# Gated graph layers with layer norm and top-2 mixture-of-experts feed-forward

A Trainium2 kernel in raw Bass, and a series of changes to it. Each change is traced through the code, then its result is given.

Phase 1 runs `LAYERS` gated graph layers over pairs of batches: for every slot the tensor engine aggregates neighbours and computes the gates, ScalarE applies Sigmoid and Tanh and writes high parts of operands, VectorE updates the state and subtracts to get the low parts, and GpSimd applies layer norms and folds the normalised tokens into `zsum`. At the end of phase 1 the tensor engine turns `zsum`, and for the last two batches `xbuf` with `rstd_last` and `mean_rstd`, into column sums in PSUM, which VectorE collects in `sumT`. Phase 2 multiplies `sumT` by the router weights, picks `TOP_K` experts for each batch, gathers their weights by DMA and runs the two expert products, the residual and a last norm. Each engine has its own instruction stream, and named semaphores such as `consts_ready`, `sums_done`, `last_step` and `dve_step` order the streams.

## The inputs

The reference program's inputs, by name, type and shape:

~~~text
x: float32 [8, 1024, 128]
adj: float32 [8, 1024, 1024]
nodemask: float32 [8, 1024]
L0_gnn_weight: float32 [5, 128, 128]
L0_gnn_w_ih: float32 [384, 128]
L0_gnn_w_hh: float32 [384, 128]
L0_gnn_b_ih: float32 [384]
L0_gnn_b_hh: float32 [384]
L0_ffn_Wr: float32 [128, 8]
L0_ffn_br: float32 [8]
L0_ffn_W1: float32 [8, 128, 256]
L0_ffn_b1: float32 [8, 256]
L0_ffn_W2: float32 [8, 256, 128]
L0_ffn_b2: float32 [8, 128]
L0_ffn_gamma: float32 [128]
L0_ffn_beta: float32 [128]
~~~

## The kernel

This version passes the check below. Parts that the changes do not touch are left out, as marked.

~~~python
from contextlib import ExitStack
import concourse.bass as bass
from concourse import mybir
ALU = mybir.AluOpType
ACT = mybir.ActivationFunctionType
F32 = mybir.dt.float32
F32R = mybir.dt.float32r
U8 = mybir.dt.uint8
U32 = mybir.dt.uint32
AX_X = mybir.AxisListType.X
P = 128
LN_EPS = 1e-5
TOP_K = 2
CAPACITY_FACTOR = 1.25
def exact(ap):
    return ap.bitcast(F32)
def build_gnn_ffn(nc, x, adj, nodemask, gnn_w, w_ih, w_hh, b_ih, b_hh, Wr, br, W1, b1, W2, b2, gamma, beta, out):
    B, N, D = x.shape
    LAYERS = gnn_w.shape[0]
    E, _, F = W1.shape
    KB = N // P
    HW = N // 2
    HK = KB // 2
    G = 3 * D
    PAIRS = B // 2
    SLOTS = 4
    S_PAIR = SLOTS * LAYERS
    LAST = LAYERS - 1
    CHUNKS = 2 * KB
    FB = F // P
    UNITS = 2 * TOP_K * FB
    CAPACITY = float(-(-B * N * 5 // (4 * E)))
    assert D == P and HW == 512 and CHUNKS == SLOTS * (LAYERS - 1) and FB == 2 and UNITS == 8 and PAIRS >= 2
    wc_dram = nc.dram_tensor("wc_dram", [LAYERS, P, 2 * G], F32, kind="Internal").ap()
    x1_dram = nc.dram_tensor("x1_dram", [B, N, D], F32, kind="Internal").ap()
    z_dram = nc.dram_tensor("z_dram", [B, N, D], F32, kind="Internal").ap()
    def batch(t, b):
        return t.rearrange("b (k p) d -> b p k d", p=P)[b]
    adj_rows = adj.rearrange("b i j -> (b i) j")
    with ExitStack() as whole:
        def alloc_in(stack, space):
            return lambda name, shape, dt=F32: stack.enter_context(space(name, shape, dt))
        def sem_in(stack):
            return lambda name: stack.enter_context(nc.semaphore(name))
        sb = alloc_in(whole, nc.sbuf_tensor)
        sem = sem_in(whole)
        ident = sb("ident", [P, P])
        zsum = sb("zsum", [P, B, D])
        neg_half = sb("neg_half", [P, KB])
        ones, minus_ones = sb("ones", [P, P]), sb("minus_ones", [P, P])
        iota_e = sb("iota_e", [B, E])
        xbuf = [sb(f"xbuf{n}", [P, KB, D]) for n in range(2)]
        xn = [sb(f"xn{n}", [P, KB, D]) for n in range(2)]
        mv2 = [sb(f"mv2_{n}", [P, KB, 2]) for n in range(2)]
        rstd_last = [sb(f"rstd_last{n}", [P, KB]) for n in range(2)]
        mean_rstd = [sb(f"mean_rstd{n}", [P, KB]) for n in range(2)]
        sumT = sb("sumT", [P, B])
        Wr_sb, br_row = sb("Wr_sb", [P, E]), sb("br_row", [1, E])
        b1_sb, b2_sb = sb("b1_sb", [E, F]), sb("b2_sb", [E, D])
        gb_row = sb("gb_row", [1, 2, D])
        params_loaded, wr_scaled = sem("params_loaded"), sem("wr_scaled")
        ident_zero, ident_ready, consts_ready = sem("ident_zero"), sem("ident_ready"), sem("consts_ready")
        waits_passed = sem("waits_passed")
        def detach(eng):
# ... lines 65 to 76 left out
        def inverse_deviation(pool, mv, rstd, stats_sem, stats_count, step_sem, step, done_sem):
            pool.wait_ge(stats_sem, stats_count)
            detach(pool)
            blocks = mv.shape[1]
            nc.gpsimd.tensor_scalar(rstd[:, 0:blocks], mv[:, :, 1], LN_EPS, None, ALU.add).then_inc(step_sem, 1)
            pool.wait_ge(step_sem, step)
            nc.gpsimd.tensor_tensor(rstd[:, 0:blocks], rstd[:, 0:blocks], neg_half[:, 0:blocks], ALU.pow).then_inc(done_sem, 1)
        def norm_apply(pool, blocks, src, dst, mv, rstd, stats_sem, stats_count, step_sem, step, done_sem):
            pool.wait_ge(stats_sem, stats_count)
            detach(pool)
            nc.gpsimd.tensor_scalar(rstd[:, 0:blocks], mv[:, :, 1], LN_EPS, None, ALU.add).then_inc(step_sem, 1)
            pool.wait_ge(step_sem, step)
            nc.gpsimd.tensor_tensor(rstd[:, 0:blocks], rstd[:, 0:blocks], neg_half[:, 0:blocks], ALU.pow).then_inc(step_sem, 1)
            pool.wait_ge(step_sem, step + 1)
            detach(pool)
            for k in range(blocks):
                ins = nc.gpsimd.tensor_scalar(dst[:, k, :], src[:, k, :], mv[:, k, 0:1], rstd[:, k:k + 1],
                                              ALU.subtract, ALU.mult)
            ins.then_inc(done_sem, 1)
        with ExitStack() as phase1:
# ... lines 97 to 132 left out
            with ExitStack() as stage0:
# ... lines 134 to 159 left out
                def _(act):
# ... lines 161 to 166 left out
                    for n in range(LAYERS):
                        act.wait_ge(wc_done, n + 1)
                        nc.scalar.activation(wc_split[n][:, 0:G], ps_wc[n % 2][:], ACT.Copy).then_inc(hi_done, 1)
                        act.wait_ge(wc_lo_done, n + 1)
                        if n == 0:
                            nc.scalar.activation(w_cur[1][:], w_cur[0][:], ACT.Copy).then_inc(w_cur_loaded[1], 16)
                            act.sem_inc(w_cur_loaded[0], 16)
                        act.dma_start(wc_dram[n], exact(wc_split[n])).then_inc(wc_stored, 16)
                @block.gpsimd
                def _(pool):
                    nc.gpsimd.memset(ident[:], 0.0).then_inc(ident_zero, 1)
                    nc.gpsimd.memset(neg_half[:], -0.5).then_inc(consts_ready, 1)
                    nc.gpsimd.memset(ones[:], 1.0).then_inc(consts_ready, 1)
                    nc.gpsimd.memset(minus_ones[:], -1.0).then_inc(consts_ready, 1)
                    nc.gpsimd.iota(iota_e[:], pattern=[[1, E]], base=0, channel_multiplier=0,
                                   allow_small_or_imprecise_dtypes=True).then_inc(consts_ready, 1)
                    pool.wait_ge(ident_zero, 1)
                    nc.gpsimd.affine_select(out=ident[:], in_=ident[:], compare_op=ALU.not_equal, fill=1.0, base=0,
                                            pattern=[[-1, P]], channel_multiplier=1).then_inc(ident_ready, 1)
                    pool.wait_ge(consts_ready, 4)
                    inverse_deviation(pool, mv1[0], rstd_first, stats_done, 1, norm_step, 1, norm_step)
                    norm_apply(pool, KB, xn[1], xn[1], mv1[1], rstd, stats_done, 2, norm_step, 3, ln1_done[1])
                    pool.wait_ge(ln1_done[1], 1)
                @block.tensor
                def _(pe):
                    pe.wait_ge(ident_ready, 1)
                    pe.wait_ge(w_loaded, 48)
# ... lines 194 to 205 left out
                    for n in range(LAYERS):
                        if n >= 2:
                            pe.wait_ge(wc_lo_done, n - 1)
                        nc.tensor.matmul(ps_wc[n % 2][:], w_T[:, n, :], w_ihT[:], start=True, stop=True).then_inc(wc_done, 1)
                @block.vector
                def _(dve):
# ... lines 212 to 243 left out
            with ExitStack() as stage1:
# ... lines 245 to 264 left out
                def half(h):
                    return slice(h * HW, (h + 1) * HW)
                def hblocks(h):
                    return slice(h * HK, (h + 1) * HK)
                def flat(ap):
# ... lines 270 to 273 left out
                def _(sp):
# ... lines 275 to 281 left out
                    def pair(p, last):
                        if not last:
                            chunk(p, 0, 2)
                            chunk(p, 0, 3)
                        if not last:
                            for lane in range(2):
                                sp.wait_ge(hT_ready[lane], 2 * LAYERS * p + 2)
                                detach(sp)
                                sp.wait_ge(nat_ready, S_PAIR * p + 2 + 2 * lane)
                                sp.dma_start(xn[lane][:], batch(x, 2 * p + 2 + lane)).then_inc(xn_loaded[lane], 16)
                        weights(0, 1, S_PAIR * p + 2)
                        with sp.Fori(1, LAST) as l:
                            if not last:
                                chunk(p, l, 0)
                                chunk(p, l, 1)
                            weights(1, l, S_PAIR * p + SLOTS * l)
                            if not last:
                                chunk(p, l, 2)
                                chunk(p, l, 3)
                            weights(0, l + 1, S_PAIR * p + SLOTS * l + 2)
                        if not last:
                            chunk(p, LAST, 0)
                            chunk(p, LAST, 1)
                        weights(1, LAST, S_PAIR * p + SLOTS * LAST)
                        if not last:
                            weights(0, 0, S_PAIR * p + SLOTS * LAST + 2)
                            weights(1, 0, S_PAIR * (p + 1))
# ... lines 309 to 319 left out
                    for lane in range(2):
                        sp.wait_ge(x1_done, 4 * (PAIRS - 1) + 2 * lane + 2)
                        sp.dma_start(batch(x1_dram, B - 2 + lane), xbuf[lane][:]).then_inc(x_last_stored, 16)
                    sp.wait_ge(x_last_stored, 32)
                @block.gpsimd
                def _(pool):
                    def norm_out(p, lane, number):
                        b = 2 * p + lane
                        pool.wait_ge(x1_done, 2 * b + 2)
                        detach(pool)
                        pool.dma_start(batch(x1_dram, b), xbuf[lane][:]).then_inc(x1z_stored, 16)
                        norm_apply(pool, KB, xbuf[lane], z_nat, mv2[lane], rstd, stats_done, number + 1,
                                   norm_step, 2 * number + 1, ln2_done)
                        pool.wait_ge(ln2_done, b + 1)
                        detach(pool)
                        pool.dma_start(batch(z_dram, b), z_nat[:]).then_inc(x1z_stored, 16)
                        nc.gpsimd.tensor_tensor(z_fold[:], z_nat[:, 0:HK, :], z_nat[:, HK:KB, :], ALU.add).then_inc(fold_step, 1)
                        pool.wait_ge(fold_step, 3 * b + 1)
                        nc.gpsimd.tensor_tensor(z_fold[:, 0:2, :], z_fold[:, 0:2, :], z_fold[:, 2:4, :], ALU.add).then_inc(fold_step, 1)
                        pool.wait_ge(fold_step, 3 * b + 2)
                        nc.gpsimd.tensor_tensor(zsum[:, b, :], z_fold[:, 0, :], z_fold[:, 1, :], ALU.add).then_inc(fold_step, 1)
                        pool.wait_ge(x1z_stored, 32 * b + 32)
                        pool.wait_ge(fold_step, 3 * b + 3)
                        pool.dma_start(xbuf[lane][:], batch(x, b + 2)).then_inc(xbuf_loaded[lane], 16)
                    pool.wait_ge(first_loaded[(CHUNKS - 1) % 6], 16 * ((CHUNKS - 1) // 6 + 1))
                    for lane in range(2):
                        pool.dma_start(xbuf[lane][:], batch(x, lane)).then_inc(xbuf_loaded[lane], 16)
                    with pool.Fori(0, PAIRS - 1) as p:
                        for lane in range(2):
# ... lines 349 to 354 left out
                    pool.wait_ge(params_loaded, 96)
                    nc.gpsimd.tensor_scalar(Wr_sb[:], Wr_sb[:], 1.0 / N, None, ALU.mult).then_inc(wr_scaled, 1)
                    for n in range(4):
                        lane, h = n // 2, n % 2
# ... lines 359 to 361 left out
                        nc.gpsimd.tensor_tensor(mean_rstd[lane][:, hblocks(h)], mv2[lane][:, hblocks(h), 0],
                                                rstd_last[lane][:, hblocks(h)], ALU.mult).then_inc(last_step, 1)
                @block.tensor
                def _(pe):
# ... lines 366 to 369 left out
                    def state_to_tokens(s, q):
                        lane, h = before(q)
                        pe.wait_ge(h_done, s)
                        for k in range(HK):
                            tr = nc.tensor.transpose(ps_t[h][:, k * P:(k + 1) * P],
                                                     hT[lane][:, h * HW + k * P:h * HW + (k + 1) * P], ident[:])
                        tr.then_inc(trans_done, 1)
                    def aggregate(lane, h, nat_count):
                        for k in range(KB):
# ... lines 379 to 382 left out
                            for part in (nat_hi, nat_lo):
                                mm = nc.tensor.matmul(ps_agg[h][:], part[lane][:, k, :], a_mat[lane][:, k, half(h)],
                                                      start=(k == 0 and part is nat_hi), stop=(k == KB - 1 and part is nat_lo))
                        mm.then_inc(agg_done, 1)
                    def gates(s, t, q, first, between):
                        lane, h = q // 2, q % 2
# ... lines 389 to 415 left out
                    def slot(p, l, q, edge="", last=False):
                        t = LAYERS * p + l
                        s = SLOTS * t + q
                        h = q % 2
                        very_first = edge == "head" and isinstance(p, int) and p == 0 and q == 0
                        def turn_result():
                            if very_first:
                                return
                            if not (isinstance(p, int) and p == 0 and edge == "head") and not (edge == "tail" and q == 3 and last):
                                pe.wait_ge(nat_ready, s + 2)
                            if edge == "head":
                                if q == 0:
                                    pe.wait_ge(hT_ready[0], 2 * t + 2)
                                else:
                                    pe.wait_ge(hT_ready[1], 2 * t + q)
                            if edge == "tail" and q == 3:
                                if last:
                                    pe.wait_ge(x1_done, 4 * p + 1)
                                else:
                                    pe.wait_ge(hT_ready[0], 2 * t + 3)
                            state_to_tokens(s, q)
                        if last and edge == "tail" and q == 3:
                            gates(s, t, q, False, lambda: None)
                            turn_result()
                        else:
                            gates(s, t, q, very_first, turn_result)
                        if edge == "head" and q < 2:
                            if not (isinstance(p, int) and p == 0):
                                pe.wait_ge(x1_done, 4 * p - 1 + q)
                            pe.wait_ge(ln1_done[1], p + 1)
                            x_to_features(1, h)
                            if q == 0:
                                if isinstance(p, int) and p == 0:
                                    pe.wait_ge(a_compared, CHUNKS)
                                else:
                                    pe.wait_ge(a_act[1], 2 * p)
                                    pe.wait_ge(a_dve[1], 2 * p)
                        if edge == "tail" and q >= 2 and not last:
                            pe.wait_ge(x1_done, 4 * p - 1 + q)
                            pe.wait_ge(ln1_done[0], p + 2)
                            x_to_features(0, h)
                            if q == 2:
                                pe.wait_ge(a_act[0], 2 * p + 2)
                                pe.wait_ge(a_dve[0], 2 * p + 2)
                        if not (edge == "tail" and q >= 2 and last):
                            aggregate(1 - q // 2, h, s + 3 if h == 0 else None)
                    def pair(p, last):
                        slot(p, 0, 2, "head")
                        slot(p, 0, 3, "")
                        with pe.Fori(1, LAST) as l:
                            for q in range(SLOTS):
                                slot(p, l, q)
                        for q in range(SLOTS):
                            slot(p, LAST, q, "tail", last)
                    pe.wait_ge(ln1_done[0], 1)
                    for h in range(2):
                        x_to_features(0, h)
                    pe.wait_ge(a_compared, KB)
                    aggregate(0, 0, 1)
                    aggregate(0, 1, None)
                    slot(0, 0, 0, "head")
                    slot(0, 0, 1, "head")
                    with pe.Fori(0, PAIRS - 1) as p:
                        pair(p, False)
                        slot(p + 1, 0, 0, "head")
                        slot(p + 1, 0, 1, "head")
                    pair(PAIRS - 1, True)
                    pe.wait_ge(fold_step, 3 * (B - 2))
                    pe.wait_ge(consts_ready, 4)
                    for b in range(B - 2):
                        mm = nc.tensor.matmul(ps_agg[1][:, b:b + 1], zsum[:, b, :], ones[:, 0:1], start=True, stop=True)
                    mm.then_inc(sums_done, 1)
                    pe.wait_ge(x1_done, 4 * PAIRS - 2)
                    state_to_tokens(S_PAIR * PAIRS, 0)
                    for lane in range(2):
                        col = B * lane
                        for k in range(KB):
                            if k % HK == 0:
                                pe.wait_ge(last_step, 3 * (2 * lane + k // HK) + 3)
                            nc.tensor.matmul(ps_agg[0][:, col:col + 1], xbuf[lane][:, k, :], rstd_last[lane][:, k:k + 1],
                                             start=(k == 0), stop=(k == KB - 1))
                        for h in range(2):
                            mm = nc.tensor.matmul(ps_agg[0][:, col + 1:col + 1 + HK], minus_ones[:], mean_rstd[lane][:, hblocks(h)],
                                                  start=(h == 0), stop=(h == 1))
                        mm.then_inc(sums_done, 1)
                @block.scalar
                def _(act):
                    def new_x_tokens(lane, h):
                        nc.scalar.activation(nat_hi[lane][:, hblocks(h), :], xn[lane][:, hblocks(h), :],
                                             ACT.Copy).then_inc(nat_hi_done, 1)
                    def new_x_features(lane, h, number):
                        act.wait_ge(xt_done, number + 1)
                        nc.scalar.activation(hT[lane][:, half(h)], ps_t[h][:], ACT.Copy).then_inc(hT_hi_done[lane], 1)
                        nc.scalar.activation(hT_hi[lane][:, half(h)], ps_t[h][:], ACT.Copy).then_inc(hT_hi_done[lane], 1)
                    def slot(p, l, q, edge="", last=False):
                        t = LAYERS * p + l
                        s = SLOTS * t + q
                        lane, h = q // 2, q % 2
                        before_lane, before_h = before(q)
                        at_start = isinstance(p, int) and p == 0 and edge == "head"
                        if not (edge == "tail" and q == 3 and last):
                            act.wait_ge(agg_done, s + 2)
                            nc.scalar.activation(agg_hi[1 - h][:], ps_agg[1 - h][:], ACT.Copy).then_inc(agg_hi_done, 1)
                        act.wait_ge(r_mm, s + 1)
                        nc.scalar.activation(cand[h][:], ps_r[:], ACT.Sigmoid, bias=bias_rz[:, 0:1]).then_inc(r_act, 1)
                        if not (at_start and q == 0):
                            new_batch = (edge == "tail" and q >= 1) or (edge == "head" and q == 0)
                            if not (new_batch and last):
                                act.wait_ge(trans_done, s)
                                if new_batch:
                                    if q == 0:
                                        act.wait_ge(ln1_done[1], p + 1)
                                    else:
                                        act.wait_ge(ln1_done[before_lane], p + 2)
                                    new_x_tokens(before_lane, before_h)
                                else:
                                    nc.scalar.activation(flat(nat_hi[before_lane][:, hblocks(before_h), :]), ps_t[before_h][:],
                                                         ACT.Copy).then_inc(nat_hi_done, 1)
                        act.wait_ge(pre_done, s + 1)
                        nc.scalar.activation(cand[h][:], cand[h][:], ACT.Tanh, bias=bias_ih[:, 2:3]).then_inc(n_act, 1)
                        act.wait_ge(z_mm, s + 1)
                        nc.scalar.activation(gate_z[h][:], ps_z[:], ACT.Sigmoid, bias=bias_rz[:, 1:2]).then_inc(z_act, 1)
                        if edge == "head" and q < 2:
                            new_x_features(1, h, 4 * p + 2 + h)
                        if edge == "tail" and q >= 2 and not last:
                            new_x_features(0, h, 4 * p + 4 + h)
                        if edge == "tail" and not last:
                            act.wait_ge(a_compared, CHUNKS * (p + 1) + (lane + 1) * KB)
                            act.wait_ge(agg_done, 4 * t + 2 * lane + 2)
                            nc.scalar.activation(a_mat[lane][:, 4 * h:4 * h + 2, :], a_next[:, KB * lane + 4 * h:KB * lane + 4 * h + 2, :],
                                                 ACT.Copy).then_inc(a_act[lane], 1)
                        if edge != "tail":
                            act.wait_ge(h_done, s + 1)
                            nc.scalar.activation(hT_hi[lane][:, half(h)], hT[lane][:, half(h)], ACT.Copy).then_inc(hT_hi_done[lane], 2)
                    def pair(p, last):
                        slot(p, 0, 2)
                        slot(p, 0, 3)
                        with act.Fori(1, LAST) as l:
                            for q in range(SLOTS):
                                slot(p, l, q)
                        for q in range(SLOTS):
                            slot(p, LAST, q, "tail", last)
# ... lines 558 to 565 left out
                    act.wait_ge(agg_done, 1)
                    nc.scalar.activation(agg_hi[0][:], ps_agg[0][:], ACT.Copy).then_inc(agg_hi_done, 1)
                    slot(0, 0, 0, "head")
                    slot(0, 0, 1, "head")
# ... lines 570 to 575 left out
                def _(dve):
                    def new_x_tokens(lane, h):
                        nc.vector.tensor_tensor(nat_lo[lane][:, hblocks(h), :], xn[lane][:, hblocks(h), :],
                                                exact(nat_hi[lane][:, hblocks(h), :]), ALU.subtract).then_inc(nat_ready, 1)
                    def new_x_features(lane, h, n):
                        dve.wait_ge(hT_hi_done[lane], 2 * n + 2)
# ... lines 582 to 667 left out
                    def pair(p, last):
                        slot(p, 0, 2, "", last)
                        slot(p, 0, 3, "", last)
                        with dve.Fori(1, LAST) as l:
                            for q in range(SLOTS):
                                slot(p, l, q, "", last)
                        for q in range(SLOTS):
                            slot(p, LAST, q, "tail", last)
# ... lines 676 to 680 left out
                    for c in range(KB, CHUNKS):
# ... lines 682 to 685 left out
                        if c == KB + 3:
                            dve.wait_ge(agg_hi_done, 1)
                            nc.vector.tensor_tensor(agg_lo[0][:], ps_agg[0][:], exact(agg_hi[0][:]), ALU.subtract).then_inc(agg_split, 1)
                    for h in range(2):
                        dve.wait_ge(nat_hi_done, h + 3)
                        new_x_tokens(1, h)
                    slot(0, 0, 0, "head")
                    slot(0, 0, 1, "head")
                    with dve.Fori(0, PAIRS - 1) as p:
                        pair(p, False)
                        slot(p + 1, 0, 0, "head")
                        slot(p + 1, 0, 1, "head")
                    pair(PAIRS - 1, True)
                    half_stats(1)
                    half_stats(2)
                    dve.wait_ge(trans_done, S_PAIR * PAIRS)
                    final_state(PAIRS - 1, 1, 1)
                    half_stats(3)
                    dve.wait_ge(sums_done, 1)
                    nc.vector.tensor_copy(sumT[:, 0:B - 2], ps_agg[1][:, 0:B - 2]).then_inc(sums_copied, 1)
                    dve.wait_ge(sums_done, 3)
                    nc.vector.tensor_reduce(sumT[:, B - 2:B], ps_agg[0][:, 0:2 * B].rearrange("p (l c) -> p l c", c=B)[:, :, 0:HK + 1],
                                            AX_X, ALU.add).then_inc(sums_copied, 1)
        with ExitStack() as phase2:
            sb, ps, sem = alloc_in(phase2, nc.sbuf_tensor), alloc_in(phase2, nc.psum_tensor), sem_in(phase2)
            C = B * TOP_K
            w_raw = [sb(f"w_raw{i}", [P, TOP_K, 2 * F]) for i in range(2)]
            w_hi = [sb(f"w_hi{i}", [P, TOP_K, 2 * F], F32R) for i in range(2)]
            w_lo = [sb(f"w_lo{i}", [P, TOP_K, 2 * F], F32R) for i in range(2)]
            z_in = [sb(f"z_in{i}", [P, KB, D]) for i in range(2)]
            z_res = [sb(f"z_res{i}", [P, KB, D]) for i in range(2)]
            x_res = [sb(f"x_res{i}", [P, KB, D]) for i in range(2)]
            zT_hi, zT_lo = sb("zT_hi", [P, N], F32R), sb("zT_lo", [P, N], F32R)
            act_out = [sb(f"act_out{i}", [P, HW]) for i in range(4)]
            g_hi = [sb(f"g_hi{i}", [P, HW], F32R) for i in range(4)]
            g_lo = [sb(f"g_lo{i}", [P, HW], F32R) for i in range(4)]
            yT = [sb(f"yT{h}", [P, HW]) for h in range(2)]
            res = [sb(f"res{h}", [P, HK, D]) for h in range(2)]
            stat6b = sb("stat6b", [P, HK, 6])
            mvb = [sb(f"mvb{h}", [P, HK, 2]) for h in range(2)]
            rstdb = [sb(f"rstdb{h}", [P, HK]) for h in range(2)]
            b1_sel = sb("b1_sel", [P, FB, C])
            b2_mix = sb("b2_mix", [P, B])
# ... lines 729 to 741 left out
            warm = sb("warm", [1, 1])
            pe_step, act_step, dve_step = (sem(n) for n in ("pe_step", "act_step", "dve_step"))
            z_last_done = [sem(f"z_last_done{n}") for n in range(2)]
            z_last_stored = sem("z_last_stored")
# ... lines 746 to 770 left out
            def half(h):
                return slice(h * HW, (h + 1) * HW)
            def hblocks(h):
                return slice(h * HK, (h + 1) * HK)
            LAST_BATCH = (B // 2 - 1, 1)
            def steps(eng, step):
# ... lines 777 to 783 left out
                with eng.Fori(0, B // 2 - 1) as i:
                    round_((i, 1))
                    round_((i + 1, 0))
                round_(LAST_BATCH, True)
            @block.sync
            def _(sp):
                def gather(bt):
                    i, parity = bt
                    for k in range(TOP_K):
                        e = sp.value_load(expert_row[0:1, bass.ds(k * B + number(bt), 1)], min_val=0, max_val=E - 1)
                        sp.dma_start(w_raw[parity][:, k, 0:F], W1[e]).then_inc(w_raw_loaded[parity], 16)
                        sp.dma_start(w_raw[parity][:, k, F:2 * F].rearrange("p (c d) -> p c d", d=D),
                                     W2.rearrange("e (c p) d -> e p c d", p=P)[e]).then_inc(w_raw_loaded[parity], 16)
# ... lines 797 to 804 left out
                def store(bt, h):
                    sp.wait_ge(out_step, 4 * (2 * number(bt) + h) + 4)
                    sp.dma_start(batch(out, number(bt))[:, hblocks(h), :], res[h][:]).then_inc(out_stored[h], 16)
                def residuals(bt):
                    parity = bt[1]
                    sp.dma_start(z_res[parity][:], batch(z_dram, number(bt) + 2)).then_inc(z_res_loaded[parity], 16)
                    sp.dma_start(x_res[parity][:], batch(x1_dram, number(bt) + 2)).then_inc(x_res_loaded[parity], 16)
                for i in range(2):
                    sp.dma_start(z_in[i][:], batch(z_dram, i)).then_inc(z_in_loaded[i], 16)
                for i in range(2):
                    sp.dma_start(z_res[i][:], batch(z_dram, i)).then_inc(z_res_loaded[i], 16)
                    sp.dma_start(x_res[i][:], batch(x1_dram, i)).then_inc(x_res_loaded[i], 16)
                for h in range(2):
                    sp.sem_inc(out_stored[h], 16)
                sp.wait_ge(dve_step, 14)
                gather((0, 0))
                gather((0, 1))
                for n in (1, 0):
                    sp.wait_ge(z_last_done[n], 1)
                    sp.dma_start(batch(z_dram, B - 2 + n), xn[n][:]).then_inc(z_last_stored, 16)
                refill((0, 0))
                refill((0, 1))
                sp.wait_ge(z_last_stored, 32)
                with sp.Fori(0, B // 2 - 2) as i:
                    for parity in range(2):
                        store((i, parity), 0)
                        refill((i + 1, parity))
# ... lines 832 to 839 left out
                for h in range(2):
                    sp.wait_ge(out_stored[h], 16 * B + 16)
            @block.gpsimd
            def _(pool):
                def split_first_weights(bt):
                    parity = bt[1]
                    for k in range(TOP_K):
                        pool.wait_ge(w_hi_done, 2 * number(bt) + k + 1)
                        nc.gpsimd.tensor_tensor(w_lo[parity][:, k, 0:F], w_raw[parity][:, k, 0:F], exact(w_hi[parity][:, k, 0:F]),
                                                ALU.subtract).then_inc(w1_split, 1)
                def finish(bt, h):
                    i, parity = bt
                    n = 2 * number(bt) + h
                    shape = [P, HK, D]
                    x_half = x_res[parity][:, hblocks(h), :]
                    inverse_deviation(pool, mvb[h], rstdb[h], res_stats, n + 1, out_step, 4 * n + 1, rstd_done)
                    pool.wait_ge(x_res_loaded[parity], 16 * i + 16)
                    nc.gpsimd.tensor_tensor(x_half, x_half, beta_all[:].unsqueeze(1).to_broadcast(shape), ALU.add).then_inc(out_step, 1)
                    pool.wait_ge(out_normed, n + 1)
                    nc.gpsimd.tensor_tensor(res[h][:], res[h][:], gamma_all[:].unsqueeze(1).to_broadcast(shape), ALU.mult).then_inc(out_step, 1)
                    pool.wait_ge(out_step, 4 * n + 3)
                    nc.gpsimd.tensor_tensor(res[h][:], res[h][:], x_half, ALU.add).then_inc(out_step, 1)
                for k in range(KB):
                    ins = nc.gpsimd.tensor_scalar(xn[0][:, k, :], xbuf[0][:, k, :], mv2[0][:, k, 0:1], rstd_last[0][:, k:k + 1],
                                                  ALU.subtract, ALU.mult)
                ins.then_inc(z_last_done[0], 1)
# ... lines 866 to 876 left out
            def _(pe):
                def tokens_to_features(bt, h):
                    n = 2 * number(bt) + h
                    pe.wait_ge(z_in_loaded[bt[1]], 16 * bt[0] + 16)
                    if not (isinstance(n, int) and n == 0):
                        pe.wait_ge(zt_split, n)
                    for k in range(HK):
                        tr = nc.tensor.transpose(ps_zt[:, k * P:(k + 1) * P], z_in[bt[1]][:, h * HK + k, :], ident[:])
                    tr.then_inc(zt_done, 1)
                def features_to_tokens(bt, h):
                    n = 2 * number(bt) + h
                    pe.wait_ge(y_copied, n + 1)
                    if not (isinstance(n, int) and n == 0):
                        pe.wait_ge(res_added, n)
                    for k in range(HK):
                        tr = nc.tensor.transpose(ps_yt[:, k * P:(k + 1) * P], yT[h][:, k * P:(k + 1) * P], ident[:])
                    tr.then_inc(yt_done, 1)
                def first_product(bt, u):
                    h, k, f = u // 4, u // 2 % 2, u % 2
                    if u % 4 == 0:
                        pe.wait_ge(zt_split, 2 * number(bt) + h + 1)
                    if u in (0, 2):
                        pe.wait_ge(w1_split, 2 * number(bt) + k + 1)
                    w_h, w_l = (w[bt[1]][:, k, f * P:(f + 1) * P] for w in (w_hi, w_lo))
                    z_h, z_l = zT_hi[:, half(h)], zT_lo[:, half(h)]
                    nc.tensor.matmul(ps_l1[u % 4][:], w_h, z_h, start=True, stop=False)
                    nc.tensor.matmul(ps_l1[u % 4][:], w_h, z_l, start=False, stop=False)
                    nc.tensor.matmul(ps_l1[u % 4][:], w_l, z_h, start=False, stop=True).then_inc(l1_done, 1)
                def second_product(bt, u):
                    h, k, f = u // 4, u // 2 % 2, u % 2
# ... lines 907 to 911 left out
                    nc.tensor.matmul(ps_y[h][:], w_h, g_lo[u % 4][:], start=False, stop=False)
                    mm = nc.tensor.matmul(ps_y[h][:], w_l, g_hi[u % 4][:], start=False, stop=(u % 4 == 3))
                    if u % 4 == 3:
                        mm.then_inc(y_mm, 1)
                def step(bt, u, last):
                    if not (last and u + 3 >= UNITS):
# ... lines 918 to 920 left out
                        features_to_tokens(previous(bt), 1)
                    if u == 2 and not last:
                        tokens_to_features(following(bt), 0)
                    if u == 5:
                        features_to_tokens(bt, 0)
                    if u == 6 and not last:
                        tokens_to_features(following(bt), 1)
                pe.wait_ge(wr_scaled, 1)
                nc.tensor.matmul(ps_logits[0:B, 0:E], sumT[:], Wr_sb[:], start=True, stop=False)
                nc.tensor.matmul(ps_logits[0:B, 0:E], ones[0:1, 0:B], br_row[:], start=False, stop=True).then_inc(pe_step, 1)
                nc.tensor.matmul(ps_bc[:, 256:384], ones[0:1, :], gb_row[:, 0, :], start=True, stop=True)
                nc.tensor.matmul(ps_bc[:, 384:512], ones[0:1, :], gb_row[:, 1, :], start=True, stop=True).then_inc(pe_step, 1)
                pe.wait_ge(dve_step, 3)
                nc.tensor.matmul(ps_load[0:B, 0:E], ones[0:B, 0:B], rw[:], start=True, stop=True).then_inc(pe_step, 1)
                tokens_to_features((0, 0), 0)
                pe.wait_ge(dve_step, 12)
                for k in range(TOP_K):
                    mm = nc.tensor.matmul(ps_rows[0:1, k * B:(k + 1) * B], top_f[:, k:k + 1], ident[0:B, 0:B], start=True, stop=True)
                mm.then_inc(pe_step, 1)
                pe.wait_ge(dve_step, 20)
                for k in range(TOP_K):
                    nc.tensor.transpose(ps_t8[0:E, k * B:(k + 1) * B], onehot[:, k, :], ident[0:B, 0:B])
                nc.tensor.transpose(ps_t8[0:E, C:C + B], w_dense[:], ident[0:B, 0:B]).then_inc(pe_step, 1)
                nc.tensor.matmul(ps_bc[:, 0:C], ones[0:B, :], w_diag[:].rearrange("b k c -> b (k c)"), start=True, stop=True)
                pe.wait_ge(dve_step, 22)
                for f in range(FB):
                    nc.tensor.matmul(ps_sel[:, f * C:(f + 1) * C], b1_sb[:, f * P:(f + 1) * P], oh_T[:], start=True, stop=True)
                nc.tensor.matmul(ps_sel[:, FB * C:FB * C + B], b2_sb[:], wd_T[:], start=True, stop=True).then_inc(pe_step, 1)
                pe.wait_ge(dve_step, 23)
                first_product((0, 0), 0)
                first_product((0, 0), 1)
                tokens_to_features((0, 0), 1)
                first_product((0, 0), 2)
                steps(pe, step)
                features_to_tokens(LAST_BATCH, 1)
            @block.scalar
            def _(act):
                def round_tokens(bt, h):
                    act.wait_ge(zt_done, 2 * number(bt) + h + 1)
                    nc.scalar.activation(zT_hi[:, half(h)], ps_zt[:], ACT.Copy).then_inc(zt_hi_done, 1)
                def copy_mixture(bt, h):
# ... lines 962 to 965 left out
                def activate(bt, u):
                    k, f = u // 2 % 2, u % 2
                    U = UNITS * number(bt) + u
# ... lines 969 to 984 left out
                def step(bt, u, last):
# ... lines 986 to 989 left out
                    if u in (1, 2) and not last:
                        round_weights(following(bt), u - 1)
                    if u == 3 and not last:
                        round_tokens(following(bt), 0)
                    if u == 4:
                        copy_mixture(bt, 0)
                    if u == 7 and not last:
                        round_tokens(following(bt), 1)
                act.wait_ge(dve_step, 1)
                nc.scalar.activation(rw[:], ps_logits[0:B, 0:E], ACT.Exp, bias=logit_max[:, 0:1],
                                     accum_out=total[:, 0:1]).then_inc(act_step, 1)
                round_tokens((0, 0), 0)
                act.wait_ge(dve_step, 7)
                nc.scalar.activation(e2[:], rw2[:], ACT.Exp, bias=logit_max[:, 1:2], accum_out=total[:, 1:2]).then_inc(act_step, 1)
                act.wait_ge(dve_step, 13)
                nc.scalar.activation(top_e[:], top[:, 0:TOP_K], ACT.Exp, bias=logit_max[:, 2:3], accum_out=total[:, 2:3]).then_inc(act_step, 1)
                nc.scalar.activation(warm[:], ones[0:1, 0:1], ACT.Gelu).then_inc(act_step, 1)
                act.wait_ge(dve_step, 23)
                for k in range(TOP_K):
                    round_weights((0, 0), k)
                activate((0, 0), 0)
                round_tokens((0, 0), 1)
                activate((0, 0), 1)
                steps(act, step)
                copy_mixture(LAST_BATCH, 1)
            @block.vector
            def _(dve):
                def split_tokens(bt, h):
                    dve.wait_ge(zt_hi_done, 2 * number(bt) + h + 1)
                    nc.vector.tensor_tensor(zT_lo[:, half(h)], ps_zt[:], exact(zT_hi[:, half(h)]), ALU.subtract).then_inc(zt_split, 1)
# ... lines 1020 to 1029 left out
                def add_residual(bt, h):
# ... lines 1031 to 1034 left out
                    dve.wait_ge(out_stored[h], 16 * number(bt) + 16)
                    nc.vector.tensor_tensor(res[h][:], ps_yt[:].rearrange("p (k d) -> p k d", d=D), z_res[parity][:, hblocks(h), :],
                                            ALU.add).then_inc(res_added, 1)
                    dve.wait_ge(res_added, n + 1)
                    token_stats(dve, HK, res[h], stat6b, mvb[h], res_step, n + 1, res_stats)
                def apply_norm(bt, h):
                    n = 2 * number(bt) + h
                    dve.wait_ge(rstd_done, n + 1)
                    detach(dve)
                    for k in range(HK):
                        ins = nc.vector.tensor_scalar(res[h][:, k, :], res[h][:, k, :], mvb[h][:, k, 0:1], rstdb[h][:, k:k + 1],
                                                      ALU.subtract, ALU.mult)
# ... lines 1047 to 1064 left out
                def step_done(ins, n):
                    ins.then_inc(dve_step, 1)
                    dve.wait_ge(dve_step, n)
                def last_z(blocks):
                    for k in blocks:
# ... lines 1070 to 1125 left out
_INS = ["x", "adj", "nodemask", "L0_gnn_weight", "L0_gnn_w_ih", "L0_gnn_w_hh", "L0_gnn_b_ih", "L0_gnn_b_hh", "L0_ffn_Wr",
        "L0_ffn_br", "L0_ffn_W1", "L0_ffn_b1", "L0_ffn_W2", "L0_ffn_b2", "L0_ffn_gamma", "L0_ffn_beta"]
def kernel(**inputs):
# ... lines 1129 to 1134 left out
    for name in _INS:
        a = _np.ascontiguousarray(inputs[name])
        arrays[f"in_{name}_dram"] = a
        args.append(nc.dram_tensor(f"in_{name}_dram", a.shape, _mybir.dt.from_np(a.dtype), kind="ExternalInput").ap())
    args.append(nc.dram_tensor("out_dram", inputs["x"].shape, F32, kind="ExternalOutput").ap())
# ... lines 1140 to 1142 left out
~~~

## The check

Each version is built for the chip and then run in the instruction-level simulator with its race detector on. The run must end, and the outputs must be finite and agree with the reference within bounds. A version can fail by a data race (a PSUM bank conflict among them), a semaphore race, a deadlock, NaN or inf, wrong values, a read of memory that it has not written, or a refusal by the build. The simulator fills memory that was never written with NaN and refuses most reads of bytes that still belong to an earlier tile.

## Change 1, to the kernel above

~~~diff
--- before.py
+++ after.py
@@ -48,7 +48,7 @@
         zsum = sb("zsum", [P, B, D])
         neg_half = sb("neg_half", [P, KB])
         ones, minus_ones = sb("ones", [P, P]), sb("minus_ones", [P, P])
-        iota_e = sb("iota_e", [B, E])
+        iota_e, capacities = sb("iota_e", [B, E]), sb("capacities", [B, E])
         xbuf = [sb(f"xbuf{n}", [P, KB, D]) for n in range(2)]
         xn = [sb(f"xn{n}", [P, KB, D]) for n in range(2)]
         mv2 = [sb(f"mv2_{n}", [P, KB, 2]) for n in range(2)]
@@ -178,6 +178,7 @@
                     nc.gpsimd.memset(neg_half[:], -0.5).then_inc(consts_ready, 1)
                     nc.gpsimd.memset(ones[:], 1.0).then_inc(consts_ready, 1)
                     nc.gpsimd.memset(minus_ones[:], -1.0).then_inc(consts_ready, 1)
+                    nc.gpsimd.memset(capacities[:], CAPACITY).then_inc(consts_ready, 1)
                     nc.gpsimd.iota(iota_e[:], pattern=[[1, E]], base=0, channel_multiplier=0,
                                    allow_small_or_imprecise_dtypes=True).then_inc(consts_ready, 1)
                     pool.wait_ge(ident_zero, 1)
~~~

The change allocates a new SBUF buffer, capacities, and fills it by a GpSimd memset that also increments consts_ready, placed ahead of the iota. Two things are to be checked: whether every wait for consts_ready at 4 still covers the writes of neg_half, ones and minus_ones that its readers need, and whether each reader of iota_e is ordered after the iota that writes it.

`neg_half`, `ones` and `minus_ones` are filled by the first three memsets that raise `consts_ready`; the memset of `capacities` is the fourth and the iota the fifth. The Trainium skill's GPSIMD Engine Reference states that a Q7 core starts an instruction once its share of the one before is finished, and that an instruction completes when all eight cores are done. A count of 4 therefore stands for the four memsets. `pool.wait_ge(consts_ready, 4)` guards the power that reads `neg_half`, and `pe.wait_ge(consts_ready, 4)` guards the products that read `ones` and `minus_ones`, so all three are covered.

The iota now lies beyond the count of 4. `iota_e` has a row per batch and a column per expert, and experts are chosen in phase 2. GpSimd issues every `fold_step` increment behind the iota on its own queue. `pe.wait_ge(fold_step, 3 * (B - 2))` precedes the first increment of `sums_done`, and `dve.wait_ge(sums_done, 1)` holds the Vector queue before phase 2. The routing on VectorE, and each engine that waits for `dve_step`, comes after the written `iota_e`.

Verdict: it passes the check.

Result: the version passed the check.

## Change 2, to the kernel above

~~~diff
--- before.py
+++ after.py
@@ -480,22 +480,23 @@
                         slot(p + 1, 0, 0, "head")
                         slot(p + 1, 0, 1, "head")
                     pair(PAIRS - 1, True)
+                    ps_sums = ps_agg[0]
                     pe.wait_ge(fold_step, 3 * (B - 2))
                     pe.wait_ge(consts_ready, 4)
                     for b in range(B - 2):
-                        mm = nc.tensor.matmul(ps_agg[1][:, b:b + 1], zsum[:, b, :], ones[:, 0:1], start=True, stop=True)
+                        mm = nc.tensor.matmul(ps_sums[:, b:b + 1], zsum[:, b, :], ones[:, 0:1], start=True, stop=True)
                     mm.then_inc(sums_done, 1)
                     pe.wait_ge(x1_done, 4 * PAIRS - 2)
                     state_to_tokens(S_PAIR * PAIRS, 0)
                     for lane in range(2):
-                        col = B * lane
+                        col = B * (lane + 1)
                         for k in range(KB):
                             if k % HK == 0:
                                 pe.wait_ge(last_step, 3 * (2 * lane + k // HK) + 3)
-                            nc.tensor.matmul(ps_agg[0][:, col:col + 1], xbuf[lane][:, k, :], rstd_last[lane][:, k:k + 1],
+                            nc.tensor.matmul(ps_sums[:, col:col + 1], xbuf[lane][:, k, :], rstd_last[lane][:, k:k + 1],
                                              start=(k == 0), stop=(k == KB - 1))
                         for h in range(2):
-                            mm = nc.tensor.matmul(ps_agg[0][:, col + 1:col + 1 + HK], minus_ones[:], mean_rstd[lane][:, hblocks(h)],
+                            mm = nc.tensor.matmul(ps_sums[:, col + 1:col + 1 + HK], minus_ones[:], mean_rstd[lane][:, hblocks(h)],
                                                   start=(h == 0), stop=(h == 1))
                         mm.then_inc(sums_done, 1)
                 @block.scalar
@@ -702,9 +703,9 @@
                     final_state(PAIRS - 1, 1, 1)
                     half_stats(3)
                     dve.wait_ge(sums_done, 1)
-                    nc.vector.tensor_copy(sumT[:, 0:B - 2], ps_agg[1][:, 0:B - 2]).then_inc(sums_copied, 1)
+                    nc.vector.tensor_copy(sumT[:, 0:B - 2], ps_agg[0][:, 0:B - 2]).then_inc(sums_copied, 1)
                     dve.wait_ge(sums_done, 3)
-                    nc.vector.tensor_reduce(sumT[:, B - 2:B], ps_agg[0][:, 0:2 * B].rearrange("p (l c) -> p l c", c=B)[:, :, 0:HK + 1],
+                    nc.vector.tensor_reduce(sumT[:, B - 2:B], ps_agg[0][:, B:3 * B].rearrange("p (l c) -> p l c", c=B)[:, :, 0:HK + 1],
                                             AX_X, ALU.add).then_inc(sums_copied, 1)
         with ExitStack() as phase2:
             sb, ps, sem = alloc_in(phase2, nc.sbuf_tensor), alloc_in(phase2, nc.psum_tensor), sem_in(phase2)
~~~

The change moves the zsum column sums from ps_agg[1] into ps_agg[0], shifts the two lanes' columns up by B, and adjusts the Vector reads. Two things are to be checked: whether the columns written in ps_agg[0] stay disjoint and match those that tensor_copy and tensor_reduce read, and whether no matmul can write the bank of ps_agg[0] while tensor_copy reads it.

With N = 1024, `KB` is 8 and `HK` is 4. The `zsum` products write columns 0 to B - 3 of `ps_agg[0]`; lane 0 writes B to B + 4 and lane 1 writes 2B to 2B + 4. `tensor_copy` reads `0:B - 2`, and `tensor_reduce` takes `B:3 * B` as two rows of B, cut to `0:HK + 1`. With B at least `HK + 1`, which that cut already needs, the columns are disjoint and match their readers.

The copy is released by `dve.wait_ge(sums_done, 1)`, which the last `zsum` product raises. Before that, VectorE waited for `trans_done` at `S_PAIR * PAIRS`, raised by the last `state_to_tokens`, directly after which the tensor engine turns to the lane products. Their waits are for `last_step` at 3, 6, 9 and 12; the copy raises `sums_copied`, which these waits do not name. So lane 1's products with `rstd_last[1]` can write column 2B while VectorE reads columns from 0.

`aggregate` fills `ps_agg[h][:]` with HW = 512 fp32 columns, a whole 2 KiB bank. The Trainium skill's PSUM page says that two engines on one bank and quadrant collide even at disjoint columns. The copy's read races the products' writes to `ps_agg[0]`.

Verdict: it fails with a data race.

Result: the version failed with a data race.

~~~text
PsumBankConflict: PSUM bank conflict (core 0): DVE READ(ps_agg0) and the earlier PE WRITE(ps_agg0) both use PSUM bank 0, partitions 0-31, and nothing orders them: the earlier instruction is PE instruction #3141 and engine DVE is only synchronized with PE instructions through #3127. Two engines may not access one 2048-byte PSUM bank within the same 32-partition quadrant at the same time, reads included and whether or not their bytes overlap (here partitions 0-127 on PE and 0-127 on DVE): the bank is one single-ported RAM per partition and the hardware does not arbitrate. On trn2 the NEFF runs to completion and NRT reports TRAINIUM_NC_ERROR_TYPE_PSUM_COLLISION (NRT_EXEC_COMPLETED_WITH_ERR, code 1004), a colliding read can return corrupted data and a colliding Activation or DVE write is mostly dropped; measured for every pairing of a PE write, an Activation read or write and a DVE read or write in one block, clean across quadrants and across banks. Order the two with a semaphore wait, or put them on different banks. (neuron-cc's scheduler fences such pairs, in a pass concourse does not run; Tile serializes the accesses to each PSUM bank.)
[cut]
~~~

## Change 3, to the kernel above

~~~diff
--- before.py
+++ after.py
@@ -488,7 +488,7 @@
                     pe.wait_ge(x1_done, 4 * PAIRS - 2)
                     state_to_tokens(S_PAIR * PAIRS, 0)
                     for lane in range(2):
-                        col = B * lane
+                        col = B * (lane + 1)
                         for k in range(KB):
                             if k % HK == 0:
                                 pe.wait_ge(last_step, 3 * (2 * lane + k // HK) + 3)
~~~

The change moves the columns of ps_agg[0] into which the tensor engine writes the two lanes' final sums up by B. Two things are to be checked: whether the highest column written, 2 * B + HK, stays inside the bank of ps_agg[0], and whether the columns that tensor_reduce reads into sumT are the ones that the two lanes' matmuls write.

`aggregate` writes `ps_agg[h][:]` from `a_mat[lane][:, k, half(h)]`, which is HW = 512 fp32 columns, so the buffer fills a bank of 2 KiB. N is 1024, `KB` is 8 and `HK` is 4. B is at most 128, since `ps_logits[0:B, 0:E]` places it on partitions, so column 2B + 4 is at most 260 and stays inside the bank.

Lane 0 now writes columns B to B + 4 and lane 1 writes 2B to 2B + 4. The reader is unchanged: `tensor_reduce` views `ps_agg[0][:, 0:2 * B]` as two rows of B and takes `0:HK + 1` of each, so it sums columns 0 to 4 and columns B to B + 4. The first five hold old results of `aggregate`, because `start=True` clears status bits and leaves the data, as the Trainium skill's PSUM page states.

`dve.wait_ge(sums_done, 3)` still follows both lanes, so nothing races. `sumT` gets leftover aggregates at B - 2 and lane 0's sums at B - 1; lane 1's sums are never read. The logits product reads `sumT`, so the last two batches are routed from wrong sums and `out` is wrong there.

Verdict: it gives wrong values.

Result: the version gave wrong values.

~~~text
output 0 (8, 1024, 128): relative error 7.857e-02 (under 2e-2 is asked for); farthest at (6, 564, 33): -0.6332269906997681 for -3.156825304031372
~~~
